# A change to a kernel

A Trainium2 kernel in raw Bass. Each change is traced through the code before it is run; then its result is given, and at the end why.

## The inputs

From the reference program:

~~~python
kernel_name = 'mk_xattn_seq_d1_seqx_r4_95ed9b'
~~~

The reference program's inputs, by name, type and shape:

~~~text
x: float32 [4, 512, 512]
ctx_2048: float32 [4, 512, 512]
mask_BxS2_bf1: bool [4, 512]
L0_xattn_ln1_w: float32 [512]
L0_xattn_ln1_b: float32 [512]
L0_xattn_q_w: float32 [512, 512]
L0_xattn_q_b: float32 [512]
L0_xattn_k_w: float32 [512, 512]
L0_xattn_k_b: float32 [512]
L0_xattn_v_w: float32 [512, 512]
L0_xattn_v_b: float32 [512]
L0_xattn_cproj_w: float32 [512, 512]
L0_xattn_cproj_b: float32 [512]
L0_xattn_ln2_w: float32 [512]
L0_xattn_ln2_b: float32 [512]
L0_xattn_fc_w: float32 [512, 2048]
L0_xattn_fc_b: float32 [2048]
L0_xattn_proj_w: float32 [2048, 512]
L0_xattn_proj_b: float32 [512]
~~~

## The kernel

This version passes the check below. Parts that the changes do not touch are left out, as marked.

~~~python
import concourse.bass as bass
from concourse import mybir
from contextlib import ExitStack
def cross_attention_block(nc: bass.Bass, x, ctxT, mask, vecs, q_w, k_w, v_w, c_w, c_b, fc_w, pj_w, pj_b, out):
    F32 = mybir.dt.float32
    R = mybir.dt.float32r
    U8 = mybir.dt.uint8
    ALU = mybir.AluOpType
    ACT = mybir.ActivationFunctionType
    AX = mybir.AxisListType
    B = 4
    SCALE = 1.0 / float(32 ** 0.5)
    EPS = 1e-5
    NS = 16
    NF = 16
    NI = 4 * NS
    NJ = B * NF
    ctx = ExitStack()
    with ctx:
        def sb(name, shape, dt):
            return ctx.enter_context(nc.sbuf_tensor(name, shape, dt))
        BIG = sb("BIG", [128, 24576], R)
        with nc.sbuf_tensor("WK", [128, 8192], R) as WK:
            pass
        with nc.sbuf_tensor("Pt", [128, 6, 2, 512], F32) as Pt, nc.sbuf_tensor("HN", [128, 4, 512], F32) as HN:
            pass
        SLX = sb("SLX", [128, 8192], R)
        with nc.sbuf_tensor("RAWY", [128, 2, 4, 512], F32) as RAWY:
            pass
        YT0 = sb("YT0", [128, 2, 4, 512], R)
        with nc.sbuf_tensor("V", [128, 16, 512], F32) as V:
            pass
        RW = sb("RW", [128, 2, 1024], F32)
        YT1 = sb("YT1", [128, 2, 4, 512], R)
        HR = sb("HR", [128, 2, 2, 512], R)
        R0 = sb("R0", [128, 4, 512], F32)
        R1 = sb("R1", [128, 4, 512], F32)
        R2 = sb("R2", [128, 4, 512], F32)
        FU = sb("FU", [128, 2, 512], F32)
        ident = sb("ident", [128, 128], F32)
        ones = sb("ones", [128, 32], F32)
        cbt = sb("cbt", [128, 512], F32)
        cols = sb("cols", [128, 28 + NF], F32)
# ... lines 44 to 49 left out
        mh = sb("mh", [128, 4], F32)
        mx = sb("mx", [128, 2, 16], F32)
        rc = sb("rc", [128, 16], F32)
        mT = sb("mT", [16, 128], R)
        def part(base, off, k):
            return base[:, off:off + 2048].rearrange("p (k n) -> p k n", k=k)
        WV = [part(BIG, i * 2048, 4) for i in range(2)]
        WKQ = [part(WK, i * 2048, 4) for i in range(4)]
        CT = [[part(BIG, 4096 + (2 * i + s) * 2048, 4) for s in range(2)] for i in range(2)]
        XT = [[part(BIG, 12288 + (2 * i + s) * 2048, 4) for s in range(2)] for i in range(2)]
        QK = [BIG[:, 20480 + i * 1024:20480 + (i + 1) * 1024].rearrange("p (s n) -> p s n", s=2) for i in range(4)]
        WC = [part(BIG, 20480 + i * 2048, 4) for i in range(2)]
        STK = [[part(BIG, 4096 * i + s * 2048, 4) for s in range(2)] for i in (1, 3, 2)]
        AT = [part(BIG, 16384 + s * 2048, 4) for s in range(2)]
        YT = [YT0, YT1]
        LN = [HN, R0, R0, R0]
        PLACE = [(BIG, 0), (BIG, 1), (BIG, 6), (BIG, 7), (BIG, 4), (BIG, 5), (SLX, 0), (SLX, 1), (BIG, 2), (BIG, 3),
                 (SLX, 2), (BIG, 8), (BIG, 9), (BIG, 10), (BIG, 11), (SLX, 3)]
        def slab(f):
            base, n = PLACE[f]
            return [base[:, 2048 * n + i * 512:2048 * n + (i + 1) * 512] for i in range(4)]
        ps = [ctx.enter_context(nc.psum_tensor(f"ps{i}", [128, 2, 512], F32)) for i in range(4)]
        def bank(i):
            return ps[i // 2][:, i % 2, :]
        qs = nc.dram_tensor("qs", (NS, 2, 4, 32, 512), F32, kind="Internal").ap()
        ks = nc.dram_tensor("ks", (NS, 2, 4, 32, 512), F32, kind="Internal").ap()
        hd = nc.dram_tensor("hd", (16, 128, 512), F32, kind="Internal").ap()
        mk = nc.dram_tensor("mk", (B, 512), F32, kind="Internal").ap()
        on = nc.dram_tensor("on", (1, 512), F32, kind="Internal").ap()
        xv = x.rearrange("b (c p) n -> b p c n", p=128)
        cv = ctxT.rearrange("b (k p) n -> b p k n", p=128)
        ov = out.rearrange("b (c p) n -> (b c) p n", p=128)
        def kp(w):
            return w.rearrange("(k p) n -> p k n", p=128)
        raw = [RAWY[:, 0], RAWY[:, 1], R0[:, :, :], R1[:, :, :]]
        RAW_X = [(3, 0), (2, 1), (0, 2), (2, 2)]
        RAW_C = [(1, 0), (1, 1), (3, 1), (1, 2)]
        S = {}
        for name in ("cst",
                     "p_pj", "p_tr", "p_ra", "p_rb", "p_pv", "p_sm", "p_cp", "p_ym", "p_fc", "p_pr",
                     "a_hi", "a_v", "a_qh", "a_xh", "a_ra", "a_pv", "a_ab", "a_ah", "a_wc", "a_g",
                     "v_hi", "v_lo", "v_bn", "v_ag", "v_ve", "v_nm", "v_mf", "v_fu", "v_ql", "v_rb", "v_t1", "v_rc",
                     "v_t2", "v_at", "v_wc", "v_ac", "v_sh", "v_sl", "v_hh", "v_hl", "v_o", "v_cp",
                     "g_rs", "g_lo", "g_xl", "g_ac", "g_al", "g_xc", "g_sl", "g_hb",
                     "d_vec", "d_m8", "d_mk", "d_on", "d_cb", "d_pb", "d_wc", "d_m"):
            S[name] = ctx.enter_context(nc.semaphore("s_" + name))
        for name, n in (("d_st", 3), ("d_qk", 4), ("d_xr", 4), ("d_hd", 4), ("d_h", 4), ("d_hb", 4), ("d_o", 4), ("d_w", 2)):
            for i in range(n):
                S[f"{name}{i}"] = ctx.enter_context(nc.semaphore(f"s_{name}{i}"))
        for i, parts in enumerate((4, 4, 2, 2)):
            for h in range(parts):
                S[f"d_raw{i}{h}"] = ctx.enter_context(nc.semaphore(f"s_d_raw{i}{h}"))
        class Lane:
            def __init__(self, eng):
                self.eng = eng
                self.met = {}
            def wait_ge(self, name, n):
                if self.met.get(name, 0) < n:
                    self.eng.wait_ge(S[name], n)
                    self.met[name] = n
        def evicted(u):
            b, n = divmod(u, 12)
            return ("a_v", 4 * b + n + 1) if n < 4 else ("v_ql", 8 * b + n - 3)
        def proj_bank(u):
            return 4 + (u + 1) % 4 if u < 44 else 6 + (u + 1) % 2
        def plan_maxima():
            rows, done, due = [], 24, []
            for s in range(NS):
                for kc in range(4):
                    for _ in range(4):
                        tile = None
                        if done < 16 * NS and (done < 16 * (s + 2) or kc >= 2):
                            tile = done
                            done += 1
# ... lines 124 to 129 left out
                        rows.append((tile, turn))
            return rows
        MAXIMA = plan_maxima()
        def plan_rings():
            a, b = {("mt", 0): 0}, {("s1", n): n for n in range(24)}
            for i in range(NI):
# ... lines 136 to 145 left out
                if i in (40, 44, 48, 52):
                    b[("yt", (i - 40) // 4)] = len(b)
            return a, b
        RA, RB = plan_rings()
        NA, NB = len(RA), len(RB)
        def added(i, hp):
            m = i // 2
            if hp and m >= 27:
                return "v_ac", m - 26
            return "g_ac", 2 * m + hp + 1 if m < 27 else m + 28
        def lows(f):
            return ("v_sl", 2 * f - 2) if 2 <= f < 5 else ("g_sl", 2 * f + 2 if f < 2 else 2 * f - 4)
        def stacked(s):
            return 32 + 112 * (s // 3 + 1)
        def last_s2(s):
            return RA[("s2", 4 * s + 3, 3)] + 1
        SLABS = (52, 53, 56, 59)
        block = ctx.enter_context(nc.Block())
        @block.sync
        def _(eng):
            sp = Lane(eng)
            def load_raw(i, src, parts):
                m = 4 // parts
                for h in range(parts):
                    eng.dma_start(raw[i][:, m * h:m * h + m, :], src[:, m * h:m * h + m, :]).then_inc(S[f"d_raw{i}{h}"], 16)
            def store_qk(b, g, which):
                kq = 8 * b + g + (4 if which else 0)
                n = kq % 4
                scr = (ks, qs)[which]
                for h, done in ((0, "a_qh"), (1, "v_ql")):
                    sp.wait_ge(done, kq + 1)
                    eng.dma_start(scr[4 * b + g, h].rearrange("j d t -> (j d) t"),
                                  QK[n][:, h, :].bitcast(F32)).then_inc(S[f"d_qk{n}"], 16)
# ... lines 179 to 183 left out
                    sp.wait_ge("p_pj", (32, 36, 44)[s])
                    sp.wait_ge("d_on", 16)
                    for row in (qd[96:97], kd[97:98]):
                        eng.dma_start(row, on.rearrange("(o a) t -> o a t", a=1).broadcast_to([1, 4, 512])).then_inc(sem, 16)
                else:
                    sp.wait_ge("p_ra", last_s2(s - 3))
                sp.wait_ge(f"d_qk{s % 4}", 32 * (2 * (s // 4) + 2))
                sp.wait_ge("d_mk", 16)
                for r, h in ((0, 0), (32, 1), (64, 0)):
                    eng.dma_start(qd[r:r + 32], qs[s, h].rearrange("j d t -> d j t")).then_inc(sem, 16)
                for r, h in ((0, 0), (32, 0), (64, 1)):
                    eng.dma_start(kd[r:r + 32], ks[s, h].rearrange("j d t -> d j t")).then_inc(sem, 16)
                eng.dma_start(kd[96:97], mk[s // 4:s // 4 + 1].rearrange(
                    "o (a t) -> o a t", a=1).broadcast_to([1, 4, 512])).then_inc(sem, 16)
            def store_max(q):
                sp.wait_ge("a_ra", RA[("mt", q)] + 1)
                eng.dma_start(STK[q % 3][0].bitcast(F32)[97:98, :, :], mT[:, :].bitcast(F32)).then_inc(S["d_m"], 16)
            def load_slab(f):
                n = f % 2
                if f < 2:
                    sp.wait_ge("p_pv", 48)
                else:
                    sp.wait_ge(*lows(f - 2))
                eng.dma_start(RW[:, n, 0:512].rearrange("p (k n) -> p k n", k=4),
                              kp(fc_w)[:, :, f * 128:(f + 1) * 128]).then_inc(S[f"d_w{n}"], 16)
                eng.dma_start(RW[:, n, 512:1024], pj_w[f * 128:(f + 1) * 128, :]).then_inc(S[f"d_w{n}"], 16)
            def ln2_load(b):
                if b == 0:
                    sp.wait_ge("p_pj", 48)
                elif b == 1:
                    sp.wait_ge("p_sm", 2 * NS)
                else:
                    sp.wait_ge("p_ym", 4 * (b - 1))
                for c in range(4):
                    sp.wait_ge(f"d_hd{c}", 16 * (b + 1))
                    eng.dma_start(LN[b][:, c, :], hd[4 * b + c]).then_inc(S[f"d_h{c}"], 16)
            for h in range(4):
                eng.dma_start(raw[0][:, h:h + 1, :], kp(v_w)[:, h:h + 1, :]).then_inc(S[f"d_raw0{h}"], 16)
                eng.dma_start(raw[1][:, h:h + 1, :], cv[0][:, h:h + 1, :]).then_inc(S[f"d_raw1{h}"], 16)
            load_raw(2, kp(k_w), 2)
            load_raw(3, xv[0], 2)
            sp.wait_ge("v_lo", 7)
            load_raw(0, kp(q_w), 2)
# ... lines 227 to 231 left out
            sp.wait_ge("cst", 3)
            eng.dma_start(on.rearrange("a (p c) -> (a p) c", c=32), ones[0:16, :]).then_inc(S["d_on"], 16)
            eng.dma_start(cbt[:, :], c_b.partition_broadcast(128)).then_inc(S["d_cb"], 16)
            sp.wait_ge("v_lo", 9)
# ... lines 236 to 262 left out
            eng.dma_start(R2[:, :, :], kp(c_w)).then_inc(S["d_wc"], 16)
            for i in range(NI):
                s, kc = divmod(i, 4)
                b = i // 16
                if kc == 0 and s >= 1 and s + 2 < NS:
                    load_stack(s + 2)
                for m in range(4):
# ... lines 270 to 320 left out
        def _(eng):
            pe = Lane(eng)
            def mm3(outp, a, b, first, last):
                eng.matmul(outp, a[0], b[0], start=first, stop=False)
                eng.matmul(outp, a[1], b[0], start=False, stop=False)
                return eng.matmul(outp, a[0], b[1], start=False, stop=last)
            def proj_V(b, cs):
                for h in range(4 if b == 0 else 2):
# ... lines 329 to 336 left out
                    for c in cs:
# ... lines 338 to 343 left out
                        if k == 3:
                            ins.then_inc(S["p_pj"], 1)
            def proj_T(b, g, which):
                u = 12 * b + (8 if which else 4) + g
                wt = WKQ[2 * which:2 * which + 2]
                acts = XT[b % 2] if which else CT[b % 2]
                for h in range(2):
                    if which:
                        pe.wait_ge("v_hi", 5)
                        if h:
                            pe.wait_ge("a_hi", 7)
                        pe.wait_ge("g_lo", 2 + h)
                        pe.wait_ge("a_xh", 4 * b + 2 + 2 * h)
                        pe.wait_ge("g_xl", 4 * b + 2 + 2 * h)
                    else:
                        pe.wait_ge("a_hi", 5 + h)
                        if h:
                            pe.wait_ge("v_lo", 9)
                        else:
                            pe.wait_ge("g_lo", 1)
                    if h == 0:
                        if u >= 44:
                            pe.wait_ge(*evicted((42, 41, 44, 45)[u - 44]))
                        else:
                            pe.wait_ge(*evicted(u - 4))
                    for k in (2 * h, 2 * h + 1):
                        ins = mm3(bank(proj_bank(u)), [w[:, k, g * 128:(g + 1) * 128] for w in wt],
                                  [a[:, k, :] for a in acts], k == 0, k == 3)
                ins.then_inc(S["p_pj"], 1)
            def x_turn(b):
                pe.wait_ge("cst", 2)
                pe.wait_ge("v_nm", 4 * (b + 1))
                for k in range(4):
                    if b:
                        pe.wait_ge("v_fu", 4 * (b - 1) + k + 1)
                    for c in range(4):
                        ins = eng.transpose(bank(k)[:, c * 128:(c + 1) * 128],
                                            raw[RAW_X[b][0]][:, c, k * 128:(k + 1) * 128], ident[:, :])
                    ins.then_inc(S["p_tr"], 1)
            def ring_a(place):
                if place >= 3:
                    pe.wait_ge("a_ra", place - 2)
                elif place:
                    pe.wait_ge(*evicted(43))
                return bank(3 + place % 3)
            def ring_b(place):
                if place >= 3:
                    pe.wait_ge("v_rb", place - 2)
                else:
                    pe.wait_ge("v_fu", 13 + place)
                return bank(place % 3)
            def s1(tile):
                s, n = divmod(tile, 16)
                qc, j = divmod(n, 4)
                Q_, K_ = STK[s % 3]
                pe.wait_ge(f"d_st{s % 3}", stacked(s))
                bk = ring_b(RB[("s1", tile)])
                eng.matmul(bk, Q_[0:97, j, qc * 128:(qc + 1) * 128], K_[0:97, j, :],
                           start=True, stop=True).then_inc(S["p_rb"], 1)
            def turn_maxima(q):
                pe.wait_ge("cst", 2)
                pe.wait_ge("v_rb", RB[("s1", 16 * q + 15)] + 1)
                bk = ring_a(RA[("mt", q)])
                eng.transpose(bk[0:16, 0:128], mx[:, q % 2, :], ident[:, :]).then_inc(S["p_ra"], 1)
            def s2(i, j):
                s, kc = divmod(i, 4)
                Q_, K_ = STK[s % 3]
                pe.wait_ge(f"d_st{s % 3}", stacked(s))
                pe.wait_ge("d_m", 16 * (s + 1))
                bk = ring_a(RA[("s2", i, j)])
                eng.matmul(bk, K_[0:98, j, kc * 128:(kc + 1) * 128], Q_[0:98, j, :],
                           start=True, stop=True).then_inc(S["p_ra"], 1)
            def pv(i):
                s, kc = divmod(i, 4)
                b, g = divmod(s, 4)
                pe.wait_ge("a_ra", RA[("s2", i, 3)] + 1)
                pe.wait_ge("a_v", 4 * (b + 1))
                if kc == 0:
                    if s:
                        pe.wait_ge("a_pv", s)
                    else:
                        pe.wait_ge(*evicted(47))
                for j in range(4):
                    r = (2 * i + j // 2) % 6
                    c = (4 * g + j) * 32
                    ins = eng.matmul(bank(6)[32 * j:32 * j + 32, :], V[:, 4 * b + kc, c:c + 32], Pt[:, r, j % 2, :],
                                     start=kc == 0, stop=kc == 3)
                ins.then_inc(S["p_pv"], 1)
            def sums(s, kc):
                i = 4 * s + kc
                pe.wait_ge("cst", 3)
                pe.wait_ge(*added(i, 0))
                pe.wait_ge(*added(i, 1))
                if kc == 1:
                    if s:
                        pe.wait_ge("v_t1", s)
                    else:
                        pe.wait_ge(*evicted(46))
                for j in range(4):
                    ins = eng.matmul(bank(7)[32 * j:32 * j + 32, :], ones[:, :], R0[:, j, :], start=kc == 1, stop=kc == 3)
                ins.then_inc(S["p_sm"], 1)
            def cproj(b, c, outp):
                pe.wait_ge("v_wc", 4)
                pe.wait_ge("a_ah", 4 * b + 4)
                pe.wait_ge("g_al", 4 * b + 4)
                for k in range(4):
                    ins = mm3(outp, [a[:, k, c * 128:(c + 1) * 128] for a in AT], [w[:, k, :] for w in WC], k == 0, k == 3)
                return ins
            def y_turn(b, k, bk):
                for c in range(4):
                    ins = eng.transpose(bk[:, c * 128:(c + 1) * 128], LN[b][:, c, k * 128:(k + 1) * 128], ident[:, :])
                return ins
            def fc(i):
                b, f = divmod(i, NF)
                sl = slab(f)
                Y = YT[b % 2]
                pe.wait_ge(*lows(f))
                pe.wait_ge("a_xh", 20 + 4 * b)
                pe.wait_ge("g_xl", 20 + 4 * b)
                if i < 2:
                    pe.wait_ge("a_ra", NA)
                else:
                    pe.wait_ge("a_g", i - 1)
                for k in range(4):
                    ins = mm3(bank(4 + i % 2), [sl[h][:, k * 128:(k + 1) * 128] for h in range(2)],
                              [Y[:, h, k, :] for h in range(2)], k == 0, k == 3)
                ins.then_inc(S["p_fc"], 1)
            def pj(i):
                b, f = divmod(i, NF)
                sl = slab(f)
                pe.wait_ge("v_hl", i + 1)
                for c in range(4):
                    if f == 0:
                        if b:
                            pe.wait_ge("v_o", 4 * (b - 1) + c + 1)
                        else:
                            pe.wait_ge("a_ra", NA)
                            pe.wait_ge("v_rb", NB)
                    mm3(bank(c), [HR[:, i % 2, h, c * 128:(c + 1) * 128] for h in range(2)], [sl[2], sl[3]],
                        f == 0, f == NF - 1).then_inc(S["p_pr"], 1)
            for b in range(B):
                if b == 0:
                    proj_V(0, range(4))
                elif b < 3:
                    proj_V(b, range(2))
                    proj_V(b, range(2, 4))
                else:
                    for c in range(4):
                        proj_V(b, [c])
                        s1(2 * c)
                        s1(2 * c + 1)
                for g in range(4):
                    if b == 0 and g == 2:
                        x_turn(0)
                    proj_T(b, g, 0)
                    if b == 3:
                        s1(8 + 2 * g)
                        s1(9 + 2 * g)
                if 0 < b < 3:
                    x_turn(b + 1)
                for g in range(4):
                    if b == 3 and g == 2:
                        turn_maxima(0)
                    proj_T(b, g, 1)
                    if b == 0 and g == 1:
                        x_turn(1)
                    if b == 3:
                        s1(16 + 2 * g)
                        s1(17 + 2 * g)
            for i in range(NI):
                s, kc = divmod(i, 4)
                b = i // 16
                s2(i, 0)
                s2(i, 1)
                for m in range(4):
                    if m >= 2:
                        s2(i, m)
                    tile, turn = MAXIMA[4 * i + m]
                    if tile is not None:
                        s1(tile)
                    if turn is not None:
                        turn_maxima(turn)
                    if m == 2 and kc == 1 and i >= 5:
                        sums(s - 1, 3)
                    if m == 2 and i >= 20 and 5 <= i % 16 < 9:
                        bk = ring_b(RB[("cp", b - 1, i % 16 - 5)])
                        cproj(b - 1, i % 16 - 5, bk).then_inc(S["p_rb"], 1)
                if kc == 3:
                    sums(s, 1)
                if i >= 1:
                    pv(i - 1)
                if i in (40, 44, 48, 52):
                    k = (i - 40) // 4
                    pe.wait_ge("v_nm", 20)
                    bk = ring_b(RB[("yt", k)])
                    y_turn(0, k, bk).then_inc(S["p_rb"], 1)
            pv(NI - 1)
            for i in range(NJ + 1):
                b, f = divmod(i, NF)
                if i < NJ:
                    fc(i)
                if i == 0:
                    sums(NS - 1, 3)
                if i >= 1:
                    pj(i - 1)
                if 2 <= i < 6:
                    if i < 4:
                        pe.wait_ge("a_pv", NS)
                        pe.wait_ge("v_t1", NS)
                    else:
                        pe.wait_ge("v_cp", i - 3)
                    cproj(3, i - 2, bank(6 + i % 2)).then_inc(S["p_cp"], 1)
                if i < NJ and b + 1 < B and 11 <= f < 15:
                    k = f - 11
                    pe.wait_ge("v_nm", 16 + 4 * (b + 1) + 4)
                    if b == 0 and k < 2:
                        pe.wait_ge("v_cp", 4 - k)
                    else:
                        pe.wait_ge("v_fu", 16 + 4 * b + k - 1)
                    y_turn(b + 1, k, bank(6 + f % 2)).then_inc(S["p_ym"], 1)
        @block.scalar
        def _(eng):
            act = Lane(eng)
            def split_ctx(b):
                i, n = RAW_C[b]
                if b >= 2:
                    act.wait_ge("p_pj", 12 * (b - 2) + 8)
                for h in range(2):
                    act.wait_ge(f"d_raw{i}{h}", 16 * (n + 1))
                    eng.activation(CT[b % 2][0][:, 2 * h:2 * h + 2, :], raw[i][:, 2 * h:2 * h + 2, :],
                                   ACT.Copy).then_inc(S["a_hi"], 1)
            def x_high(b):
                for k in range(4):
                    act.wait_ge("v_fu", 4 * b + k + 1)
                    eng.activation(XT[b % 2][0][:, k, :], R2[:, k, :], ACT.Copy).then_inc(S["a_xh"], 1)
            def qk_high(b, g, which):
                kq = 8 * b + 4 * which + g
                u = 12 * b + 4 + 4 * which + g
                n = kq % 4
                act.wait_ge("d_vec", 16)
                act.wait_ge("p_pj", u + 1)
                if kq >= 4:
                    act.wait_ge(f"d_qk{n}", 32 * (kq // 4))
                eng.activation(QK[n][:, 0, :], bank(proj_bank(u)), ACT.Identity,
                               bias=vec[:, 3 - which, g:g + 1]).then_inc(S["a_qh"], 1)
            def copy_maxima(q):
                place = RA[("mt", q)]
                act.wait_ge("p_ra", place + 1)
                if q:
                    act.wait_ge("d_m", 16 * q)
                eng.activation(mT[:, :], bank(3 + place % 3)[0:16, 0:128], ACT.Copy, scale=-1.0).then_inc(S["a_ra"], 1)
            def exp(i, j):
                r = (2 * i + j // 2) % 6
                place = RA[("s2", i, j)]
                act.wait_ge("p_ra", place + 1)
                if i < 3:
                    act.wait_ge("p_pj", 48)
                else:
                    act.wait_ge("p_pv", i - 2)
                    act.wait_ge(*added(i - 3, j // 2))
                eng.activation(Pt[:, r, j % 2, :], bank(3 + place % 3), ACT.Exp, scale=SCALE).then_inc(S["a_ra"], 1)
            def split_out(s):
                b, g = divmod(s, 4)
                ta = R1[:, 3, :]
                act.wait_ge("v_at", s + 1)
                eng.activation(ta, ta, ACT.Identity, bias=vec[:, 4, g:g + 1]).then_inc(S["a_ab"], 1)
                act.wait_ge("a_ab", s + 1)
                if g == 0:
                    if b:
                        act.wait_ge("p_rb", RB[("cp", b - 1, 3)] + 1)
                    else:
                        act.wait_ge("p_pj", 48)
                eng.activation(AT[0][:, g, :], ta, ACT.Copy).then_inc(S["a_ah"], 1)
            def copy_pv(s):
                act.wait_ge("p_pv", 4 * s + 4)
                if s:
                    act.wait_ge("v_at", s)
                else:
                    act.wait_ge("g_lo", 7)
                eng.activation(R1[:, 0, :], bank(6), ACT.Copy).then_inc(S["a_pv"], 1)
            def gelu(i):
                b, f = divmod(i, NF)
                n = i % 2
                g = HN[:, n, :] if i < 12 else R1[:, n, :]
                act.wait_ge("p_fc", i + 1)
                if i < 2:
                    act.wait_ge("p_rb", RB[("yt", 3)] + 1)
                elif i in (12, 13):
                    act.wait_ge("v_at", NS)
                else:
                    act.wait_ge("v_hl", i - 1)
                eng.activation(g, bank(4 + i % 2), ACT.Gelu_apprx_tanh, bias=fcb[:, f:f + 1]).then_inc(S["a_g"], 1)
            eng.dma_start(cols[:, :], vecs).then_inc(S["d_vec"], 16)
            for h in range(4):
                act.wait_ge(f"d_raw1{h}", 16)
                eng.activation(CT[0][0][:, h:h + 1, :], raw[1][:, h:h + 1, :], ACT.Copy).then_inc(S["a_hi"], 1)
            for h in range(2):
                act.wait_ge(f"d_raw2{h}", 16)
                eng.activation(WKQ[0][:, 2 * h:2 * h + 2, :], raw[2][:, 2 * h:2 * h + 2, :], ACT.Copy).then_inc(S["a_hi"], 1)
            act.wait_ge("d_raw01", 32)
            eng.activation(WKQ[2][:, 2:4, :], raw[0][:, 2:4, :], ACT.Copy).then_inc(S["a_hi"], 1)
            for b in range(B):
                for c in range(4):
                    act.wait_ge("p_pj", 12 * b + c + 1)
                    eng.activation(V[:, 4 * b + c, :], bank(proj_bank(12 * b + c)), ACT.Copy).then_inc(S["a_v"], 1)
                for g in range(4):
                    if b == 0 and g == 2:
                        x_high(0)
                    qk_high(b, g, 0)
                if b < 3:
                    split_ctx(b + 1)
                    if b:
                        x_high(b + 1)
                for g in range(4):
                    if b == 3 and g == 2:
                        copy_maxima(0)
                    qk_high(b, g, 1)
                    if b == 0 and g == 1:
                        x_high(1)
            for i in range(NI):
                s, kc = divmod(i, 4)
                exp(i, 0)
                exp(i, 1)
                for m in range(4):
                    if m >= 2:
                        exp(i, m)
                    turn = MAXIMA[4 * i + m][1]
                    if turn is not None:
                        copy_maxima(turn)
                if i >= 5 and kc == 3 and (s - 1) % 4:
                    split_out(s - 1)
                if i >= 5 and kc == 0 and (s - 2) % 4 == 0:
                    split_out(s - 2)
                if i >= 1 and (i - 1) % 4 == 3:
                    copy_pv((i - 1) // 4)
                if i in (40, 44, 48, 52):
                    k = (i - 40) // 4
                    act.wait_ge("v_rb", RB[("yt", k)] + 1)
                    eng.activation(YT0[:, 0, k, :], FU[:, k % 2, :], ACT.Copy).then_inc(S["a_xh"], 1)
# ... lines 683 to 688 left out
            for i in range(NJ):
# ... lines 690 to 693 left out
                if b + 1 < B and 11 <= f < 15:
                    k = f - 11
                    act.wait_ge("v_fu", 16 + 4 * b + k + 1)
                    if k == 0 and b:
                        act.wait_ge("p_fc", 16 * b)
                    elif k == 0:
                        act.wait_ge("p_pv", NI)
                    eng.activation(YT[(b + 1) % 2][:, 0, k, :], FU[:, k % 2, :], ACT.Copy).then_inc(S["a_xh"], 1)
        @block.vector
        def _(eng):
            dve = Lane(eng)
            def statistics(src, slot, n, c):
                eng.bn_stats(st[:, c, :], src[:, c, :]).then_inc(S["v_bn"], 1)
            def variances(slot, n):
                dve.wait_ge("v_bn", 4 * n + 4)
                for c in range(4):
                    eng.bn_aggr(mv[:, slot, c, :], st[:, c, :]).then_inc(S["v_ag"], 1)
                dve.wait_ge("v_ag", 4 * n + 4)
                eng.tensor_scalar(ve[:, slot, :], mv[:, slot, :, 1], EPS, None, ALU.add).then_inc(S["v_ve"], 1)
            def norm(src, slot, n, c):
                dve.wait_ge("g_rs", n + 1)
                eng.tensor_scalar(src[:, c, :], src[:, c, :], mv[:, slot, c, 0:1], rs[:, slot, c:c + 1],
                                  ALU.subtract, ALU.mult).then_inc(S["v_nm"], 1)
            def x_norm(b):
                i, n = RAW_X[b]
                for c in range(4):
                    dve.wait_ge(f"d_raw{i}{c // 2}", 16 * (n + 1))
                    statistics(raw[i], b % 2, b, c)
                variances(b % 2, b)
                for c in range(4):
                    norm(raw[i], b % 2, b, c)
            def x_affine(b):
                dve.wait_ge("d_vec", 16)
                if b == 0:
                    dve.wait_ge("d_mk", 16)
                if b >= 2:
                    dve.wait_ge("p_pj", 12 * (b - 2) + 12)
                for k in range(4):
                    dve.wait_ge("p_tr", 4 * b + k + 1)
                    if b:
                        dve.wait_ge("g_xl", 4 * (b - 1) + k + 1)
                    eng.tensor_scalar(R2[:, k, :], bank(k), vec[:, 0, k:k + 1], vec[:, 1, k:k + 1],
                                      ALU.mult, ALU.add).then_inc(S["v_fu"], 1)
            def qk_low(b, g, which):
                kq = 8 * b + 4 * which + g
                u = 12 * b + 4 + 4 * which + g
                dve.wait_ge("d_vec", 16)
                dve.wait_ge("a_qh", kq + 1)
                eng.scalar_tensor_tensor(
                    out=QK[kq % 4][:, 1, :], in0=bank(proj_bank(u)), scalar=vec[:, 3 - which, g:g + 1],
                    in1=QK[kq % 4][:, 0, :].bitcast(F32), op0=ALU.add, op1=ALU.subtract).then_inc(S["v_ql"], 1)
            def maximum(tile):
                s, n = divmod(tile, 16)
                qc, j = divmod(n, 4)
                place = RB[("s1", tile)]
                dve.wait_ge("p_rb", place + 1)
                if s >= 2:
                    dve.wait_ge("p_ra", RA[("mt", s - 2)] + 1)
                eng.tensor_reduce(mx[:, s % 2, 4 * j + qc:4 * j + qc + 1], bank(place % 3),
                                  AX.X, ALU.max).then_inc(S["v_rb"], 1)
            def divide_a(s):
                dve.wait_ge("p_sm", 2 * s + 2)
                eng.transpose(R1[:, 1, :], bank(7)).then_inc(S["v_t1"], 1)
            def divide_b(s):
                dve.wait_ge("v_t1", s + 1)
                eng.reciprocal(rc[:, :], R1[:, 1, 0:512:32]).then_inc(S["v_rc"], 1)
                dve.wait_ge("v_rc", s + 1)
                eng.transpose(R1[:, 2, :].rearrange("p (a b) -> p a b", b=32),
                              rc[:, :].rearrange("p (a o) -> p a o", o=1).broadcast_to([128, 16, 32])).then_inc(S["v_t2"], 1)
            def divide_c(s):
                dve.wait_ge("v_t2", s + 1)
                dve.wait_ge("a_pv", s + 1)
                if s:
                    dve.wait_ge("g_al", s)
                eng.tensor_tensor(R1[:, 3, :], R1[:, 0, :], R1[:, 2, :], ALU.mult).then_inc(S["v_at"], 1)
            def split_slab(f):
# ... lines 770 to 772 left out
                if f < 2:
                    dve.wait_ge("p_pj", 48)
                elif f < 4:
                    dve.wait_ge("p_ra", last_s2(13))
                elif f < 6:
                    dve.wait_ge("p_ra", NA)
                else:
                    dve.wait_ge("p_pv", NI)
                    dve.wait_ge(*added(NI - 1, 0))
                    dve.wait_ge(*added(NI - 1, 1))
                if 11 <= f < 15:
                    dve.wait_ge("p_cp", 4)
                if f == 15:
                    dve.wait_ge("v_hl", 12)
                for h in range(2):
                    eng.tensor_copy(sl[2 * h], RW[:, n, 512 * h:512 * h + 512]).then_inc(S["v_sh"], 1)
                    if 2 <= f < 5:
                        dve.wait_ge("v_sh", 2 * f + h + 1)
                        eng.tensor_tensor(sl[2 * h + 1], RW[:, n, 512 * h:512 * h + 512], sl[2 * h].bitcast(F32),
                                          ALU.subtract).then_inc(S["v_sl"], 1)
            for h in range(4):
# ... lines 794 to 811 left out
            eng.tensor_scalar(mf, mf, 2.0 ** 127, None, ALU.mult).then_inc(S["v_mf"], 1)
            dve.wait_ge("d_raw00", 32)
            eng.tensor_copy(WKQ[2][:, 0:2, :], raw[0][:, 0:2, :]).then_inc(S["v_hi"], 1)
            for b in range(B):
                if b == 3:
                    for tile in range(8):
                        maximum(tile)
                if 0 < b < 3:
                    x_norm(b + 1)
                for g in range(4):
                    if b == 0 and g == 2:
                        x_affine(0)
                        x_norm(1)
                    qk_low(b, g, 0)
                    if b == 3:
                        maximum(8 + 2 * g)
                        maximum(9 + 2 * g)
                if 0 < b < 3:
                    x_affine(b + 1)
                for g in range(4):
                    qk_low(b, g, 1)
                    if b == 0 and g == 1:
                        x_affine(1)
                    if b == 3:
                        maximum(16 + 2 * g)
                        maximum(17 + 2 * g)
            for i in range(NI):
                s, kc = divmod(i, 4)
                b = i // 16
                for m in range(4):
                    tile = MAXIMA[4 * i + m][0]
                    if tile is not None:
                        maximum(tile)
                    if m == 1 and i >= 5 and kc == 2:
                        divide_a(s - 1)
                    if m == 1 and i >= 5 and kc == 3:
                        divide_c(s - 1)
                    if m == 2 and i >= 20 and 5 <= i % 16 < 9:
                        c = i % 16 - 5
                        place = RB[("cp", b - 1, c)]
                        dve.wait_ge("p_rb", place + 1)
                        dve.wait_ge("g_xc", 4 * (b - 1) + c + 1)
                        eng.tensor_tensor(R2[:, c, :], bank(place % 3), R2[:, c, :], ALU.add).then_inc(S["v_rb"], 1)
                if i >= 5 and kc == 2:
                    divide_b(s - 1)
                if i >= 54 and kc % 2:
                    r = (2 * i + 1) % 6
                    dve.wait_ge("a_ra", RA[("s2", i, 3)] + 1)
                    dve.wait_ge("p_sm", i // 2)
                    eng.tensor_tensor(R0[:, 2:4, :], Pt[:, (r - 2) % 6, :, :], Pt[:, r, :, :], ALU.add).then_inc(S["v_ac"], 1)
                if i in (40, 44, 48, 52):
                    k = (i - 40) // 4
                    place = RB[("yt", k)]
                    dve.wait_ge("p_rb", place + 1)
                    if k >= 2:
                        dve.wait_ge("g_xl", 16 + k - 1)
                    eng.tensor_scalar(FU[:, k % 2, :], bank(place % 3), vec[:, 5, k:k + 1], vec[:, 6, k:k + 1],
                                      ALU.mult, ALU.add).then_inc(S["v_rb"], 1)
                if 1 <= i <= 4:
                    dve.wait_ge("a_wc", i)
                    eng.tensor_tensor(WC[1][:, i - 1, :], R2[:, i - 1, :], WC[0][:, i - 1, :].bitcast(F32),
                                      ALU.subtract).then_inc(S["v_wc"], 1)
                if 26 <= i < 30:
                    dve.wait_ge(f"d_h{i - 26}", 16)
                    statistics(HN, 0, 4, i - 26)
                if i == 30:
                    variances(0, 4)
                if 31 <= i < 39 and i % 2:
                    norm(HN, 0, 4, (i - 31) // 2)
                if i in SLABS:
                    split_slab(SLABS.index(i))
            split_slab(4)
            split_slab(5)
            for i in range(NJ + 1):
                b, f = divmod(i, NF)
                if i < NJ:
# ... lines 888 to 890 left out
                    if i < 2:
                        dve.wait_ge("p_pv", NI)
                    else:
                        dve.wait_ge("p_pr", 4 * (i - 1))
# ... lines 895 to 901 left out
                if i >= 1 and f == 0:
                    for c in range(4):
                        dve.wait_ge("p_pr", 4 * (i - 1) + c + 1)
                        dve.wait_ge("g_hb", 4 * (b - 1) + c + 1)
                        eng.tensor_tensor(R2[:, c, :], bank(c), R2[:, c, :], ALU.add).then_inc(S["v_o"], 1)
                if 2 <= i < 6:
                    c = i - 2
                    dve.wait_ge("p_cp", c + 1)
                    dve.wait_ge("g_xc", 12 + c + 1)
                    eng.tensor_tensor(R2[:, c, :], bank(6 + i % 2), R2[:, c, :], ALU.add).then_inc(S["v_cp"], 1)
                if 1 <= i < 10:
                    split_slab(i + 5)
                if i == 13:
                    split_slab(15)
                if i < NJ and b + 1 < B:
                    if 3 <= f < 7:
                        dve.wait_ge(f"d_h{f - 3}", 16 * (b + 2))
                        statistics(R0, (b + 1) % 2, 5 + b, f - 3)
                    if f == 6:
                        variances((b + 1) % 2, 5 + b)
                    if 7 <= f < 11:
                        norm(R0, (b + 1) % 2, 5 + b, f - 7)
                    if 11 <= f < 15:
                        k = f - 11
                        dve.wait_ge("p_ym", 4 * b + k + 1)
                        dve.wait_ge("g_xl", 16 + 4 * b + k + 3)
                        eng.tensor_scalar(FU[:, k % 2, :], bank(6 + f % 2), vec[:, 5, k:k + 1], vec[:, 6, k:k + 1],
                                          ALU.mult, ALU.add).then_inc(S["v_fu"], 1)
        @block.gpsimd
        def _(eng):
            pool = Lane(eng)
            def low(dst, src, high, name):
                eng.tensor_tensor(dst, src, high.bitcast(F32), ALU.subtract).then_inc(S[name], 1)
            def root(slot, n):
                pool.wait_ge("cst", 4)
                pool.wait_ge("v_ve", n + 1)
                eng.tensor_tensor(rs[:, slot, :], ve[:, slot, :], mh[:, :], ALU.pow).then_inc(S["g_rs"], 1)
            def x_low(b):
                for k in range(4):
                    pool.wait_ge("a_xh", 4 * b + k + 1)
                    low(XT[b % 2][1][:, k, :], R2[:, k, :], XT[b % 2][0][:, k, :], "g_xl")
            def ctx_low(b):
                i = RAW_C[b][0]
                for h in range(2):
                    pool.wait_ge("a_hi", 6 + 2 * b + h)
                    low(CT[b % 2][1][:, 2 * h:2 * h + 2, :], raw[i][:, 2 * h:2 * h + 2, :],
                        CT[b % 2][0][:, 2 * h:2 * h + 2, :], "g_lo")
            def out_low(s):
                pool.wait_ge("a_ah", s + 1)
                low(AT[1][:, s % 4, :], R1[:, 3, :], AT[0][:, s % 4, :], "g_al")
            def y_low(b, k):
                pool.wait_ge("a_xh", 16 + 4 * b + k + 1)
                low(YT[b % 2][:, 1, k, :], FU[:, k % 2, :], YT[b % 2][:, 0, k, :], "g_xl")
            def slab_low(f):
                sl = slab(f)
                for h in range(2):
                    pool.wait_ge("v_sh", 2 * f + h + 1)
                    low(sl[2 * h + 1], RW[:, f % 2, 512 * h:512 * h + 512], sl[2 * h], "g_sl")
            eng.memset(ident[:, :], 0.0).then_inc(S["cst"], 1)
            pool.wait_ge("cst", 1)
            eng.affine_select(out=ident[:, :], in_=ident[:, :], compare_op=ALU.not_equal, fill=1.0, base=0,
                              pattern=[[-1, 128]], channel_multiplier=1).then_inc(S["cst"], 1)
            eng.memset(ones[:, :], 1.0).then_inc(S["cst"], 1)
            eng.memset(mh[:, :], -0.5).then_inc(S["cst"], 1)
            pool.wait_ge("a_hi", 5)
            low(WKQ[1][:, 0:2, :], raw[2][:, 0:2, :], WKQ[0][:, 0:2, :], "g_lo")
            root(0, 0)
            pool.wait_ge("v_hi", 5)
            low(WKQ[3][:, 0:2, :], raw[0][:, 0:2, :], WKQ[2][:, 0:2, :], "g_lo")
            pool.wait_ge("a_hi", 7)
            low(WKQ[3][:, 2:4, :], raw[0][:, 2:4, :], WKQ[2][:, 2:4, :], "g_lo")
            x_low(0)
            root(1, 1)
            ctx_low(1)
            x_low(1)
            for b in (2, 3):
                root(b % 2, b)
                ctx_low(b)
                x_low(b)
            for i in range(NI):
                s, kc = divmod(i, 4)
                b = i // 16
                if kc % 2:
                    for hp in range(2 if i < 54 else 1):
                        r = (2 * i + hp) % 6
                        pool.wait_ge("a_ra", RA[("s2", i, 2 * hp + 1)] + 1)
                        if i == 1:
                            pool.wait_ge("p_tr", 16)
                        else:
                            pool.wait_ge("p_sm", i // 2)
                        eng.tensor_tensor(R0[:, 2 * hp:2 * hp + 2, :], Pt[:, (r - 2) % 6, :, :], Pt[:, r, :, :],
                                          ALU.add).then_inc(S["g_ac"], 1)
                if i >= 5 and kc == 3 and (s - 1) % 4:
                    out_low(s - 1)
                if i >= 5 and kc == 0 and (s - 2) % 4 == 0:
                    out_low(s - 2)
                if i in (40, 44, 48, 52):
                    y_low(0, (i - 40) // 4)
                if 10 <= i % 16 < 14:
                    c = i % 16 - 10
                    pool.wait_ge("d_cb", 16)
                    pool.wait_ge(f"d_xr{c}", 16 * (b + 1))
                    eng.tensor_tensor(R2[:, c, :], R2[:, c, :], cbt[:, :], ALU.add).then_inc(S["g_xc"], 1)
                if i == 30:
                    root(0, 4)
                if i in SLABS[:2]:
                    slab_low(SLABS.index(i))
            slab_low(5)
            for i in range(NJ):
                b, f = divmod(i, NF)
                if i == 0:
                    out_low(NS - 1)
# ... lines 1014 to 1017 left out
                if f == (8 if b == 0 else 3):
                    for c in range(4):
                        pool.wait_ge("d_pb", 16)
                        pool.wait_ge(f"d_hb{c}", 16 * (b + 1))
                        eng.tensor_tensor(R2[:, c, :], R2[:, c, :], cbt[:, :], ALU.add).then_inc(S["g_hb"], 1)
                if b + 1 < B:
                    if f == 6:
# ... lines 1025 to 1027 left out
_PRE = "L0_xattn_"
_COLS = ["ln1_w", "ln1_b", "q_b", "k_b", "v_b", "ln2_w", "ln2_b", "fc_b"]
_REST = ["q_w", "k_w", "v_w", "cproj_w", "cproj_b", "fc_w", "proj_w", "proj_b"]
def kernel(**inputs):
# ... lines 1032 to 1043 left out
    for n, a in data.items():
        a = _np.ascontiguousarray(a)
        arrays[f"in_{n}"] = a
        args.append(nc.dram_tensor(f"in_{n}", a.shape, _mybir.dt.from_np(a.dtype), kind="ExternalInput").ap())
    args.append(nc.dram_tensor("out_0", (4, 512, 512), _mybir.dt.float32, kind="ExternalOutput").ap())
    cross_attention_block(nc, *args)
    r = _run(nc, [arrays], core_ids=[0])
    return r.results[0]["out_0"]
~~~

## The check

Each version is built for the chip and then run in the instruction-level simulator with its race detector on. The run must end, and the outputs must be finite and agree with the reference within bounds. A version can fail by a data race, a semaphore race, a deadlock, NaN or inf, wrong values, a read of memory that it has not written, or a refusal by the build. The simulator fills memory that was never written with NaN and refuses most reads of bytes that still belong to an earlier tile. The race detector takes semaphore waits and drains, with what follows from them, as order. Queue order serves between TensorE's matmuls and transposes, except in the row-tile case below; on another engine it does not order a compute instruction's write after an earlier compute instruction's read, whatever the distance. It also counts as data races, when nothing orders them, two engines on one PSUM bank and 32-partition quadrant, reads included; two matmuls from different row tiles of one tiling mode into one bank and quadrant; and two Pool instructions in which different Q7 cores both read or both write the same 16 partitions, the cores being counted from each operand's start partition. A wait on an engine's compute instruction covers its earlier compute instructions. Most reads of SBUF or PSUM bytes last written under another tensor's name are refused, padding included.

## Change 1, to the kernel above

~~~diff
--- before.py
+++ after.py
@@ -68,6 +68,11 @@
         def slab(f):
             base, n = PLACE[f]
             return [base[:, 2048 * n + i * 512:2048 * n + (i + 1) * 512] for i in range(4)]
+        PAIR = [R0[:, :, :], RW.rearrange("p a (h t) -> p (a h) t", h=2)]
+        def pair(m):
+            return PAIR[m % 2 if m < 22 else 0]
+        def pair_before(m):
+            return m - 1 if m < 23 else m
         ps = [ctx.enter_context(nc.psum_tensor(f"ps{i}", [128, 2, 512], F32)) for i in range(4)]
         def bank(i):
             return ps[i // 2][:, i % 2, :]
@@ -202,6 +207,7 @@
                 n = f % 2
                 if f < 2:
                     sp.wait_ge("p_pv", 48)
+                    sp.wait_ge("p_sm", 22)
                 else:
                     sp.wait_ge(*lows(f - 2))
                 eng.dma_start(RW[:, n, 0:512].rearrange("p (k n) -> p k n", k=4),
@@ -440,8 +446,13 @@
                     else:
                         pe.wait_ge(*evicted(46))
                 for j in range(4):
-                    ins = eng.matmul(bank(7)[32 * j:32 * j + 32, :], ones[:, :], R0[:, j, :], start=kc == 1, stop=kc == 3)
+                    ins = eng.matmul(bank(7)[32 * j:32 * j + 32, :], ones[:, :], pair(i // 2)[:, j, :], start=kc == 1, stop=kc == 3)
                 ins.then_inc(S["p_sm"], 1)
+            def columns(i):
+                if i >= 4:
+                    sums((i - 4) // 4, (i - 4) % 4 + 1)
+                pv(i - 2)
+                pv(i - 1)
             def cproj(b, c, outp):
                 pe.wait_ge("v_wc", 4)
                 pe.wait_ge("a_ah", 4 * b + 4)
@@ -505,7 +516,7 @@
                     if b == 3 and g == 2:
                         turn_maxima(0)
                     proj_T(b, g, 1)
-                    if b == 0 and g == 1:
+                    if b == 0 and g == 3:
                         x_turn(1)
                     if b == 3:
                         s1(16 + 2 * g)
@@ -516,6 +527,8 @@
                 s2(i, 0)
                 s2(i, 1)
                 for m in range(4):
+                    if m == 2 and i >= 2 and i % 2 == 0:
+                        columns(i)
                     if m >= 2:
                         s2(i, m)
                     tile, turn = MAXIMA[4 * i + m]
@@ -523,21 +536,15 @@
                         s1(tile)
                     if turn is not None:
                         turn_maxima(turn)
-                    if m == 2 and kc == 1 and i >= 5:
-                        sums(s - 1, 3)
                     if m == 2 and i >= 20 and 5 <= i % 16 < 9:
                         bk = ring_b(RB[("cp", b - 1, i % 16 - 5)])
                         cproj(b - 1, i % 16 - 5, bk).then_inc(S["p_rb"], 1)
-                if kc == 3:
-                    sums(s, 1)
-                if i >= 1:
-                    pv(i - 1)
                 if i in (40, 44, 48, 52):
                     k = (i - 40) // 4
                     pe.wait_ge("v_nm", 20)
                     bk = ring_b(RB[("yt", k)])
                     y_turn(0, k, bk).then_inc(S["p_rb"], 1)
-            pv(NI - 1)
+            columns(NI)
             for i in range(NJ + 1):
                 b, f = divmod(i, NF)
                 if i < NJ:
@@ -658,7 +665,7 @@
                     if b == 3 and g == 2:
                         copy_maxima(0)
                     qk_high(b, g, 1)
-                    if b == 0 and g == 1:
+                    if b == 0 and g == 3:
                         x_high(1)
             for i in range(NI):
                 s, kc = divmod(i, 4)
@@ -830,7 +837,7 @@
                     x_affine(b + 1)
                 for g in range(4):
                     qk_low(b, g, 1)
-                    if b == 0 and g == 1:
+                    if b == 0 and g == 3:
                         x_affine(1)
                     if b == 3:
                         maximum(16 + 2 * g)
@@ -842,7 +849,7 @@
                     tile = MAXIMA[4 * i + m][0]
                     if tile is not None:
                         maximum(tile)
-                    if m == 1 and i >= 5 and kc == 2:
+                    if m == 2 and i >= 5 and kc == 2:
                         divide_a(s - 1)
                     if m == 1 and i >= 5 and kc == 3:
                         divide_c(s - 1)
@@ -857,8 +864,8 @@
                 if i >= 54 and kc % 2:
                     r = (2 * i + 1) % 6
                     dve.wait_ge("a_ra", RA[("s2", i, 3)] + 1)
-                    dve.wait_ge("p_sm", i // 2)
-                    eng.tensor_tensor(R0[:, 2:4, :], Pt[:, (r - 2) % 6, :, :], Pt[:, r, :, :], ALU.add).then_inc(S["v_ac"], 1)
+                    dve.wait_ge("p_sm", pair_before(i // 2))
+                    eng.tensor_tensor(pair(i // 2)[:, 2:4, :], Pt[:, (r - 2) % 6, :, :], Pt[:, r, :, :], ALU.add).then_inc(S["v_ac"], 1)
                 if i in (40, 44, 48, 52):
                     k = (i - 40) // 4
                     place = RB[("yt", k)]
@@ -987,9 +994,9 @@
                         pool.wait_ge("a_ra", RA[("s2", i, 2 * hp + 1)] + 1)
                         if i == 1:
                             pool.wait_ge("p_tr", 16)
-                        else:
-                            pool.wait_ge("p_sm", i // 2)
-                        eng.tensor_tensor(R0[:, 2 * hp:2 * hp + 2, :], Pt[:, (r - 2) % 6, :, :], Pt[:, r, :, :],
+                        elif i >= 5:
+                            pool.wait_ge("p_sm", pair_before(i // 2))
+                        eng.tensor_tensor(pair(i // 2)[:, 2 * hp:2 * hp + 2, :], Pt[:, (r - 2) % 6, :, :], Pt[:, r, :, :],
                                           ALU.add).then_inc(S["g_ac"], 1)
                 if i >= 5 and kc == 3 and (s - 1) % 4:
                     out_low(s - 1)
~~~

### Trace

1. The diff, in order.
 - New `PAIR`, `pair(m)`, `pair_before(m)`: even m below 22 and every m from 22 take R0, odd m below 22 takes RW viewed as [128, 4, 512].
 - `load_slab`: f < 2 also waits `p_sm` 22.
 - `sums` reads `pair(i // 2)` into bank 7; new `columns(i)` issues one `sums` and two `pv`.
 - PE, ACT and DVE: `x_turn(1)`, `x_high(1)`, `x_affine(1)` move from g == 1 to g == 3.
 - PE main loop: `columns(i)` at m == 2 for even i >= 2; the old `sums` and `pv` calls go; `columns(NI)` ends it.
 - DVE: `divide_a` moves to m == 2; the late adds use `pair` and `pair_before`.
 - Pool: adds write `pair(i // 2)`; the wait on `p_sm` starts at i >= 5.

2. View and legality. RW is [128, 2, 1024] F32, 8 KiB per partition; `p a (h t) -> p (a h) t` with h=2 gives 4 rows of 512, contiguous. So `pair(1)[:, 0:2]` is RW[:, 0, :] and `[:, 2:4]` is RW[:, 1, :]. SBUF operands of Pool, DVE and the matmul's moving side, F32 like `ones`: legal. No allocation is added.

3. Count of `sums`. `columns(4)` issues sums(0,1), `columns(6)` sums(0,3), `columns(8)` sums(1,1), and `columns(64)` sums(15,1). sums(15,3) stays after fc(0). The m-th pair is thus summed by `p_sm` = m+1. The two-slot scheme needs `p_sm` >= m-1 before pair m: m=2 waits 1, m=22 waits 21 (pair 20 was the last in R0), m=23 waits 23 (pair 22). The slot arithmetic closes, and `p_sm` 22 before `load_slab(0)` covers pair 21, the last in RW.

4. Does the new PE order deadlock? exp(3,j) waits `p_pv` 1, given by columns(2). exp(5,0) waits `p_pv` 3 and exp(6,0) waits 4, both from columns(4). exp(7,0) waits 5, from columns(6), which comes before s2(6,2). columns(6) needs `g_ac` 4, which needs exp(3,3), issued earlier. sums(s,1) at columns(4s+4) waits `v_t1` s; divide_a(s-1) runs on DVE at i=4s+2 after sums(s-1,3) in columns(4s+2), and its maximum at m == 2 comes from an s1 issued after those columns. pv(4s) in columns(4s+2) waits `a_pv` s, and copy_pv(s-1) needs pv(4s-1) from columns(4s). The last columns(64) needs exp(63,3) and pair 30 only. No cycle in the printed lines.

5. Moved x_turn(1). It writes banks 0 to 3; projections use `4 + (u + 1) % 4` at these units, so banks are disjoint. The waits on `v_nm`, `v_fu` and `p_tr` move together on the three engines, and Pool's x_low(1) follows by `a_xh`. Pool's i == 1 add into R0 still waits `p_tr` 16. The lines of proj_V are partly left out; nothing printed breaks here.

6. Who else owns the bytes of RW? The allocations read: `with nc.sbuf_tensor("V", [128, 16, 512], F32) as V: pass`, then `RW = sb(...)`, YT1, HR. V is 16 × 2 KiB = 32 KiB and is released at once. RW (8 KiB), YT1 (16 KiB) and HR (8 KiB) sum to exactly 32 KiB on the same place. RW is therefore V[:, 0:4, :], the value rows of batch 0. RW[:, 0] holds V tiles 0 and 1, RW[:, 1] holds tiles 2 and 3. The old `p_pv` 48 before `load_slab(0)` fits that: pv of batch 0, i = 0 to 15, was finished by then.

7. Are those V tiles dead when Pool first writes RW? pv(i) reads `V[:, 4 * b + kc, c:c + 32]`, for i = 0..15 tiles 0..3 repeatedly. Pool writes `pair(1)` at i = 3. Its waits there are `a_ra` at RA[("s2", 3, 1)]+1, then RA[("s2", 3, 3)]+1; `elif i >= 5` leaves out any `p_sm` wait, and no `p_pv` wait is present.

8. The order at i = 3, half by half. For hp = 0, `a_ra` of exp(3,1) follows `p_ra` of s2(3,1), which on PE is after columns(2), so pv(0) and pv(1), readers of tiles 0 and 1, are covered. For hp = 1, the write covers tiles 2 and 3. pv(2) and pv(3) read tiles 2 and 3 and are issued in columns(4), after s2(4,1). exp(3,3) depends on s2(3,3), which is before them, and its `p_pv` wait is 1. So Pool's write is not after pv(2).

9. Is pv(2) after Pool's write instead? columns(4) first runs sums(0,1), whose `added(1, ·)` waits are `g_ac` 1 and 2; the write in question gives `g_ac` 4. pv(2) waits `a_ra` of exp(2,3) and `a_v` 4. ring_a before s2(4,1) reaches back to an exp of tile 3, not to Pool. Nothing orders PE's read of V tile 2 and Pool's write of RW[:, 1]: a race on every schedule. By pace, Pool first spends its hp = 0 add of 1024 elements, which by the Trainium skill's GPSIMD engine reference costs about 2.6 cycles per element at 1.2 GHz, roughly 2.2 µs, so pv(2) probably reads before the write and its value is still V's.

10. What follows if the run goes on? columns(6) starts with sums(0,3), which waits `g_ac` 4, and then pv(4) reads V tile 0, last written as RW. That read is ordered after the overwrite, hence certain to be refused under the other tensor's name. The same happens at pv(5) to pv(15). It comes later than the pair in step 9.

11. The remaining places. DVE's late adds (i >= 54) take m >= 27, all R0, with `pair_before(m) = m`: as before. divide_a only reads bank 7 after `p_sm` 2s+2, and the next start there waits `v_t1`. Both close.

12. Weighing. Pool's i = 3, hp = 1 write into RW over V tiles 2 and 3 is unordered with pv(2) and pv(3) and is met first. The refused read at pv(4) is equally certain but later, and would be the report only if races were gathered after the run. The forecast is a data race.

Verdict before the run: it fails with a data race (chance of passing: 3 in 100).

### Result

The version failed with a data race.

~~~text
RaceCondition: Single-core race (core 0)
READ(V) without proper synchronization with prior op WRITE(RW) which is Pool instruction #42, but this READ is only synchronized with Pool instructions through #40.
Prior Instruction I-7699 :  PL TensorTensor wait:S[s_a_ra]>=18 out=[dt.float32@RW_set+1024:[[2048, 128], [1, 1024]]] in=[dt.float32@Pt_set+5120:[[6144, 128], [1, 1024]], dt.float32@Pt_set+1024:[[6144, 128], [1, 1024]]] op=AluOpType.add  update:S[s_g_ac]++1
Current Instruction I-1500 :  PE Matmult out=[dt.float32@ps3_set:[[1024, 32], [1, 512]]] in=[dt.float32@Pt_set+4096:[[6144, 128], [1, 512]], dt.float32@V_set+1024:[[8192, 128], [1, 32]]] start_tensor_calc=False stop_tensor_calc=False tile_size=(128, 32) tile_position=(0, 0) 
~~~

## Trying a fix

Steps 6 to 9 found it: Pool #42 (I-7699) writes RW_set+1024 as pair 1's second half, and pv(2) (I-1500) reads V_set+1024. Batch 0's odd pairs need bytes other than V's: HN, idle until `ln2_load(0)`, serves below pair 8; RW from pair 9.

~~~diff
--- before.py
+++ after.py
@@ -69,7 +69,9 @@
             base, n = PLACE[f]
             return [base[:, 2048 * n + i * 512:2048 * n + (i + 1) * 512] for i in range(4)]
-        PAIR = [R0[:, :, :], RW.rearrange("p a (h t) -> p (a h) t", h=2)]
+        PAIR = [R0[:, :, :], RW.rearrange("p a (h t) -> p (a h) t", h=2), HN[:, :, :]]
         def pair(m):
-            return PAIR[m % 2 if m < 22 else 0]
+            if m >= 22 or m % 2 == 0:
+                return PAIR[0]
+            return PAIR[2 if m < 8 else 1]
         def pair_before(m):
             return m - 1 if m < 23 else m
@@ -217,4 +219,5 @@
                 if b == 0:
                     sp.wait_ge("p_pj", 48)
+                    sp.wait_ge("p_sm", 8)
                 elif b == 1:
                     sp.wait_ge("p_sm", 2 * NS)
~~~

HN lies over `WKQ[3]`, dead once the exponentials have waited `p_pj` 48. Pair 9 waits `p_sm` 8, issued in `columns(18)`, after pv(15) last read tiles 0 to 3, which also removes the refused read at pv(4). `ln2_load(0)` now waits `p_sm` 8, before the cproj of i = 21. The risk is an unprinted early user of HN, or a later fault so far hidden; a pass is likely. Chance of passing: 84 in 100.

The patched version passed the check.

The run bears out the cause; the patched version was not run on a chip. The patch cures the fault and keeps two alternating buffers below pair 22, so the adds keep the overlap that the change gives them. The new `p_sm` 8 wait was not tested alone and may repeat order that `d_hd` brings, through left-out stores. Another mend, not run, would keep batch 0's pairs in `R0`, with each of them after the first, and pair 8 too, waiting for the sums of the pair before it.

## Why change 1 failed

The rule that decides is the check's: a read and a write of the same bytes by two engines need a wait or a drain, or what follows from them, that puts one after the other. Before the change `RW` was first written by `load_slab(0)`, behind `p_pv` 48, so batch 0's value rows were dead by then.

A chip is harmed too (not run): pv(4) to pv(15) read exponential sums in place of V, whatever the timing of pv(2).

The trace in hindsight. The forecast was right, and steps 6 to 9 decided it. One guess went the other way: step 9 has pv(2) "probably" reading before the write, with V's value still there, but the message lists the Pool write as the prior instruction and the matmul's read as the current one, so in the simulator the write came first. Step 4's "only" for `columns(64)` leaves out `v_t1` 15, for which `sums(15, 1)` waits as well; the same step names that wait in its general form. Neither slip touches the verdict, which rests on the missing order and not on the pace. Step 10's later fault follows from the code but was not run; the patched version lacks it, since `RW` is first used at pair 9. Step 5 rested partly on left-out lines of proj_V; the patched version keeps that move and passes.

To carry over. When a change puts an existing buffer to use earlier than before, work out from the allocation scopes which tensor held those bytes, and find that tensor's last reader and the wait that puts the new write after it.
